# A change to a kernel

A Trainium2 kernel in raw Bass. Each change is traced through the code before it is run; then its result is given, and at the end why.

## The inputs

From the reference program:

~~~python
kernel_name = 'mk_cond_seq_d1_seqx_r4_e2ad25'
~~~

The reference program's inputs, by name, type and shape:

~~~text
x: float32 [2, 1024, 256]
itok_B_34_63: int32 [2]
fside_Bx16xSxS_0: float32 [2, 16, 1024, 1024]
mask_Bx1xSxS_bk0: bool [2, 1, 1024, 1024]
L0_cond_W_ada: float32 [256, 512]
L0_cond_b_ada: float32 [512]
L0_cond_Wq: float32 [256, 256]
L0_cond_bq: float32 [256]
L0_cond_Wk: float32 [256, 256]
L0_cond_bk: float32 [256]
L0_cond_Wv: float32 [256, 256]
L0_cond_bv: float32 [256]
L0_cond_Wo: float32 [256, 256]
L0_cond_bo: float32 [256]
L0_cond_W1: float32 [256, 1024]
L0_cond_b1: float32 [1024]
L0_cond_W2: float32 [1024, 256]
L0_cond_b2: float32 [256]
L0_cond_g2: float32 [256]
L0_cond_beta2: float32 [256]
~~~

## The kernel

This version passes the check below. Parts that the changes do not touch are left out, as marked.

~~~python
import math
from contextlib import ExitStack
import numpy as np
import concourse.bass as bass
from concourse import mybir
P = 128
B, S, D, H, F = 2, 1024, 256, 16, 1024
HD = D // H
U = B * H
T = S // P
DC = D // P
FC = F // P
GT = 4
GN = GT * P
NG = S // GN
# ... lines 16 to 19 left out
QUADS = 4
QW = S // QUADS
# ... lines 22 to 27 left out
EPS = 1e-5
MASKED = -3.0e38
NO_KEY = 1.5e38
# ... lines 31 to 37 stand in the diff
TWO_PI_3 = 2 * math.pi - TWO_PI_1 - TWO_PI_2
PI_BELOW = 3.1415925
F32 = mybir.dt.float32
# ... lines 41 to 46 left out
def layer_kernel(nc, a, out):
    q_parts = nc.dram_tensor("q_parts", (U, PARTS, HD, S), BF16, kind="Internal").ap()
    k_parts = nc.dram_tensor("k_parts", (U, PARTS, HD, S), BF16, kind="Internal").ap()
    x1_dram = nc.dram_tensor("x1_dram", (B, S, D), F32, kind="Internal").ap()
    ctx = ExitStack()
    with ctx:
        def sb(name, shape, dt=F32):
            return ctx.enter_context(nc.sbuf_tensor(name, shape, dt))
        def sem(name):
            return ctx.enter_context(nc.semaphore(name))
# ... lines 57 to 61 left out
        def as_row(name, n):
            return a[name].rearrange("(o n) -> o n", o=1).broadcast_to([P, n])
        def as_columns(name):
            return a[name].rearrange("(c p) -> p c", p=P)
# ... lines 66 to 68 left out
        def early_sb(name, shape, dt=F32):
            return early.enter_context(nc.sbuf_tensor(name, shape, dt))
        ident, ident_bf = sb("ident", [P, P]), sb("ident_bf", [P, P], BF16)
        v_all = sb("v_all", [P, U, T, HD])
        ctx_all = sb("ctx_all", [P, B, T, D])
        q_st = sb("q_st", [P, 2, S], BF16)
        k_st = sb("k_st", [P, 2, S], BF16)
        v_st = sb("v_st", [P, 2, T, VW])
        raw_ctx = sb("raw_ctx", [P, QW])
        neg_max = sb("neg_max", [P, 2, T])
        inv_sum = sb("inv_sum", [P, QW // P, QUADS])
        cols = sb("cols", [P, 2 * FC + 2 * DC])
        t_i, t_bf = sb("t_i", [P, B], I32), sb("t_bf", [P, B], BF16)
        w_o = early_sb("w_o", [P, DC, D])
        w_1 = early_sb("w_1", [P, DC, F])
        w_2 = early_sb("w_2", [P, FC, D])
# ... lines 85 to 90 stand in the diff
        taken = [0]
        def carve(*shape, dt=F32):
            n = int(np.prod(shape)) // {U8: 4, BF16: 2}.get(dt, 1)
# ... lines 94 to 103 left out
        def over(row, n):
            return row.rearrange("p (o k) -> p o k", o=1).broadcast_to([P, n, row.shape[-1]])
        x1 = ctx_all
        mask_u8 = [carve(T, S, dt=U8) for _ in range(B)]
        w_q, w_k, w_v = (carve(DC, D) for _ in range(3))
        w_ada = carve(DC, 2 * D)
        mod = carve(B, 2 * D)
# ... lines 111 to 115 left out
        b_v = carve(D)
        b_ada = carve(2 * D)
        small = carve(32)
        freqs, b_q, b_k, b_qs = small[:, 0:1], small[:, 1:3], small[:, 3:5], small[:, 5:7]
        t_f, t_q, t_hi, t_lo = small[:, 8:10], small[:, 10:12], small[:, 12:14], small[:, 14:16]
        angle, turns, silu, e_neg = small[:, 16:20], small[:, 20:24], small[:, 24:28], small[:, 28:32]
        stats = carve(B, T, 6)
        mean_var = carve(B, T, 2)
# ... lines 124 to 130 stand in the diff
        silu_ready, ada_ready = sem("silu_ready"), sem("ada_ready")
        var_ready, std_ready, x1_ready = sem("var_ready"), sem("std_ready"), sem("x1_ready")
        xT_ready, xT_saved = sem("xT_ready"), sem("xT_saved")
# ... lines 134 to 142 left out
        def load_bias(sp, u, t):
            sp.dma_start(ring[:, t, :], a["bias"][u, t * P:(t + 1) * P, :]).then_inc(bias_in[t], 16)
        def load_stacks(sp, u, parity):
            for src, dst, stack in ((q_parts, q_st, Q_STACK), (k_parts, k_st, K_STACK)):
                for slot, first, end in stack:
                    rows = slice(slot * HD, (slot + end - first) * HD)
                    sp.dma_start(dst[rows, parity, :], src[u, first:end, :, :].rearrange("a d s -> (a d) s"))\
                      .then_inc(stacks_in[parity], 16)
        def stored_parts(groups):
            return 16 * PARTS * groups
        def b_qk(n):
            return (b_qs, b_k)[n // DC][:, n % DC:n % DC + 1]
# ... lines 155 to 161 stand in the diff
        ffn_loads = [
            (w_o[:, :, :], as_chunks("Wo")), (w_1[:, :, :], as_chunks("W1")), (w_2[:, :, :], as_chunks("W2")),
            (b_1, as_columns("b1")),
            (g_2, as_columns("g2")), (beta_2, as_columns("beta2")),
        ]
        def project_v(pe, k):
            for i in range(2):
                pe.wait_ge(v_saved, 2 * k + i + 1)
                for j in range(2):
                    t = 2 * i + j
                    for kc in range(DC):
                        last = nc.tensor.matmul(banks[:, 4 + i, j * D:(j + 1) * D],
# ... lines 174 to 176 left out
        def save_v(dve, k):
            b, g = divmod(k, NG)
            for i in range(2):
                dve.wait_ge(v_ready, 2 * k + i + 1)
                kt = g * GT + 2 * i
                nc.vector.tensor_tensor(
                    v_all[:, b * H:(b + 1) * H, kt:kt + 2, :].rearrange("p h t d -> p t h d"),
                    banks[:, 4 + i, :].rearrange("p (t h d) -> p t h d", t=2, h=H),
                    over(b_v, 2).rearrange("p t (h d) -> p t h d", h=H),
                    ALU.add).then_inc(v_saved, 1)
        block = ctx.enter_context(nc.Block())
        @block.sync
        def _(sp):
            for dst, src in early_loads:
                sp.dma_start(dst, src, allow_slow_non_contiguous=True).then_inc(early_in, 16)
            sp.dma_start(w_ada, as_chunks("W_ada")).then_inc(w_ada_in, 16)
            for b in range(B):
                sp.dma_start(x1[:, b, :, :], a["x"][b, :, :].rearrange("(t p) d -> p t d", p=P))\
                  .then_inc(x_in_ready[b], 16)
                for dst, src in (const_loads if b == 0 else []):
                    sp.dma_start(dst, src, allow_slow_non_contiguous=True).then_inc(consts_in, 16)
            for b in range(B):
                sp.dma_start(mask_u8[b], a["mask"][b, :, :].rearrange("(t p) k -> p t k", p=P))\
# ... lines 200 to 208 stand in the diff
                if k + 1 < B * NG:
                    store_x1(k + 1)
                if k == NG:
                    for s in range(2):
                        for n in range(QK):
                            sp.wait_ge(parts_saved[s][n], stored_parts(NG // 2))
                    load_stacks(sp, 0, 0)
                    load_stacks(sp, 1, 1)
                for n in range(QK):
                    sp.wait_ge(part3_ready[b], QK * g + n + 1)
                    dst = (q_parts, k_parts)[n // DC]
                    first_head = b * H + (n % DC) * (H // DC)
                    for part in range(PARTS):
                        sp.dma_start(dst[first_head:first_head + H // DC, part, :, g * GN:(g + 1) * GN],
                                     qk_parts[k % 2][:, n, part, :]).then_inc(parts_saved[k % 2][n], 16)
        @block.gpsimd
        def _(pool):
# ... lines 226 to 231 left out
            pool.tensor_copy(ident_bf[:, :], ident[:, :]).then_inc(fixed_ready, 1)
            for dst, src in ffn_loads:
                pool.dma_start(dst, src, allow_slow_non_contiguous=True).then_inc(ffn_w_in, 16)
        @block.scalar
        def _(act):
# ... lines 237 to 240 left out
            def deviation(b):
                act.wait_ge(var_ready, b + 1)
                act.activation(rstd[:, b, :], mean_var[:, b, :, 1], ACT.Sqrt).then_inc(std_ready, 1)
# ... lines 244 to 247 left out
            act.activation(w_q, w_q, ACT.Copy, scale=HD ** -0.5).then_inc(w_q_scaled, 1)
            def copy_xT(k):
                act.wait_ge(xT_ready, k + 1)
                for c in range(DC):
                    act.activation(xT[k % 2][:, c, :], banks[:, c, :], ACT.Copy).then_inc(xT_saved, 1)
            def convert_mask(first, end):
                for i in range(first, min(end, T * B)):
                    if i % T == 0:
                        act.wait_ge(mask_in[i // T], 16)
                    act.activation(neg_mask[:, i // T, i % T, :], mask_u8[i // T][:, i % T, :], ACT.Copy,
                                   scale=MASKED).then_inc(mask_done, 1)
            def second_part(k, n):
                m = QK * k + n
                act.wait_ge(residue_ready, 2 + m + 1)
                act.activation(qk_parts[k % 2][:, n, 1, :], residue[m % RESIDUES], ACT.Copy)\
# ... lines 263 to 265 left out
            for k in range(B * NG):
                b, g = divmod(k, NG)
                for n in range(QK):
# ... lines 269 to 271 left out
                    act.activation(qk_parts[k % 2][:, n, 0, :], banks[:, 2 + n % 2, :], ACT.Identity,
# ... lines 273 to 285 left out
        def _(dve):
# ... lines 287 to 291 left out
            dve.sem_inc(residue_ready, 2)
            dve.sem_inc(v_saved, 2)
            dve.sem_inc(shifted, LEAD)
# ... lines 295 to 333 left out
            nc.vector.tensor_scalar(b_qs, b_q, HD ** -0.5, None, ALU.mult).then_inc(b_qs_ready, 1)
            variance(0)
            def modulate(k):
                b, g = divmod(k, NG)
                tiles = range(g * GT, (g + 1) * GT)
                if g == 0:
# ... lines 340 to 342 left out
                    step(nc.vector.tensor_tensor(mod[:, b, :], banks[:, 6 + b, :], b_ada, ALU.add))
                    step(nc.vector.tensor_scalar(mod[:, b, 0:D], mod[:, b, 0:D], 1.0, None, ALU.add))
                for t in tiles:
                    last = nc.vector.scalar_tensor_tensor(
                        x1[:, b, t, :], x1[:, b, t, :], mean_var[:, b, t, 0:1], mod[:, b, 0:D],
                        ALU.subtract, ALU.mult)
                step(last)
                for t in tiles:
                    last = nc.vector.scalar_tensor_tensor(
                        x1[:, b, t, :], x1[:, b, t, :], rstd[:, b, t:t + 1], mod[:, b, D:2 * D],
                        ALU.mult, ALU.add)
                last.then_inc(x1_ready, 1)
            def third_part(k, n):
                m = QK * k + n
                dve.wait_ge(part2_ready, m + 1)
                nc.vector.tensor_tensor(qk_parts[k % 2][:, n, 2, :], residue[m % RESIDUES],
                                        qk_parts[k % 2][:, n, 1, :], ALU.subtract).then_inc(part3_ready[0], 1)
            modulate(0)
            for k in range(B * NG):
                b, g = divmod(k, NG)
# ... lines 363 to 366 left out
                for n in range(QK):
                    m = QK * k + n
                    dve.wait_ge(part1_ready, m + 1)
                    if m >= RESIDUES:
                        b_free, n_free = divmod(m - RESIDUES, QK * NG)
                        dve.wait_ge(part3_ready[b_free], n_free + 1)
                    nc.vector.scalar_tensor_tensor(residue[m % RESIDUES], banks[:, 2 + n % 2, :], b_qk(n),
                                                   qk_parts[k % 2][:, n, 0, :], ALU.add, ALU.subtract)\
# ... lines 375 to 382 left out
        def _(pe):
            pe.sem_inc(xT_saved, DC)
            pe.wait_ge(silu_ready, 1)
            pe.wait_ge(w_ada_in, 16)
            for i in range(B):
                for c in range(DC):
                    last = nc.tensor.matmul(banks[:, 6 + i, :], silu_wide[:, c * B + i, :], w_ada[:, c, :],
# ... lines 390 to 392 left out
            def transpose_x1(k):
                b, g = divmod(k, NG)
                pe.wait_ge(x1_ready, k + 1)
                pe.wait_ge(xT_saved, DC * k + DC)
                for c in range(DC):
                    for i in range(GT):
                        last = nc.tensor.transpose(banks[:, c, i * P:(i + 1) * P],
                                                   x1[:, b, g * GT + i, c * P:(c + 1) * P], ident[:, :])
# ... lines 401 to 404 left out
            for k in range(B * NG):
                for n in range(QK):
                    w, c = (w_q, w_k)[n // DC], n % DC
                    pe.wait_ge(residue_ready, QK * k + n + 1)
                    for kc in range(DC):
                        if n == 0:
                            pe.wait_ge(xT_saved, DC + DC * k + kc + 1)
                        last = nc.tensor.matmul(banks[:, 2 + n % 2, :], w[:, kc, c * P:(c + 1) * P],
# ... lines 413 to 416 left out
                    project_v(pe, k)
        masked = sem("masked")
# ... lines 419 to 425 stand in the diff
        back_ready = sem("back_ready")
        inv_ready, ctx_stored = sem("inv_ready"), sem("ctx_stored")
# ... lines 428 to 436 stand in the diff
            act.activation(raw_ctx[:, :], banks[:, 6, 0:QW], ACT.Copy).then_inc(raw_saved, 1)
        def back(pe, u):
# ... lines 439 to 445 stand in the diff
            dve.wait_ge(back_ready, u + 2)
            nc.vector.reciprocal(inv_sum[:, :, :], out_back[:, :, :, HD]).then_inc(inv_ready, 1)
        def normalise(dve, u):
            dve.wait_ge(inv_ready, u + 1)
            dst = ctx_all[:, bass.ds(u // H, 1), :, bass.ds((u % H) * HD, HD)]\
                .rearrange("p o (j i) d -> p (o i) j d", i=QW // P)
            nc.vector.tensor_tensor(
                dst, out_back[:, :, :, 0:HD],
                inv_sum[:, :, :].rearrange("p i (j o) -> p i j o", o=1)
                .broadcast_to([P, QW // P, QUADS, HD]),
                ALU.mult).then_inc(ctx_stored, 1)
        def transpose_ctx(pe, k):
            b, g = divmod(k, NG)
            for c in range(DC):
                for i in range(GT):
                    last = nc.tensor.transpose(banks[:, DC * g + c, i * P:(i + 1) * P],
                                               ctx_all[:, b, g * GT + i, c * P:(c + 1) * P], ident[:, :])
# ... lines 463 to 469 left out
        def _(sp):
            def head(u, parity, ahead=True):
                for t in range(T):
                    sp.wait_ge(pt_ready[1], T + T * u - T + t + 1)
                    load_bias(sp, u, t)
                    if t == 5 and ahead:
                        sp.wait_ge(scores_ready, T * u)
                        load_stacks(sp, u + 1, 1 - parity)
            for s in range(2):
                for n in range(QK):
                    sp.wait_ge(parts_saved[s][n], stored_parts(NG * B // 2))
            head(1, 1)
            head_pairs(sp, 2, U - 2, head)
            head(U - 2, 0)
            head(U - 1, 1, ahead=False)
        @block.gpsimd
        def _(pool):
            def mask(u, t):
                pool.wait_ge(bias_in[t], 16 * u + 16)
                pool.tensor_tensor(
                    ring[:, t, :], ring[:, t, :],
                    neg_mask[:, bass.ds(u // H, 1), t, :].rearrange("p o k -> p (o k)"),
                    ALU.add).then_inc(masked, 1)
# ... lines 493 to 499 stand in the diff
                pool.wait_ge(part2_ready, m + 1)
                pool.tensor_tensor(qk_parts[k % 2][:, n, 2, :], residue[m % RESIDUES],
                                   qk_parts[k % 2][:, n, 1, :], ALU.subtract).then_inc(part3_ready[1], 1)
# ... lines 503 to 507 left out
            head_pairs(pool, H, U, head)
        @block.vector
        def _(dve):
            def shift(u, parity, t):
# ... lines 512 to 514 left out
                else:
                    in_ring = (masked, len(POOL_MASKED) * u + POOL_MASKED.index(t) + 1)
                wait_apart(dve, (scores_ready, T * u + t + 1), in_ring)
                nc.vector.tensor_tensor_reduce(
                    out=ring[:, t, :], in0=banks[:, s:s + 2, :].rearrange("p b n -> p (b n)"),
                    in1=ring[:, t, :], scale=-1.0, scalar=NO_KEY, op0=ALU.add, op1=ALU.min,
                    accum_out=neg_max[:, parity, t:t + 1]).then_inc(shifted, 1)
            def head(u, parity, normalises=True, ahead=True):
                for t in range(T):
                    if t == 0:
                        dve.wait_ge(pv_done, u + 1)
                    if t + LEAD < T:
# ... lines 527 to 542 stand in the diff
            head(0, 0, normalises=False)
            head(1, 1, normalises=False)
            head_pairs(dve, 2, U - 2, head)
            head(U - 2, 0)
            head(U - 1, 1, ahead=False)
            invert_sums(dve, U - 2)
            normalise(dve, U - 2)
        @block.scalar
        def _(act):
# ... lines 552 to 555 left out
            def head(u, parity, saves=True, ahead=True):
                for t in range(T):
# ... lines 558 to 561 left out
                    if t == 0:
                        act.wait_ge(pv_done, u + 1)
                        if saves:
                            save_raw(act, u - 2)
                    if t == 4:
                        act.activation(
                            v_st[:, parity, :, 0:HD],
                            v_all[:, bass.ds(u, 1), :, :].rearrange("p o t d -> p (o t) d"),
                            ACT.Copy).then_inc(v_staged, 1)
                    for half in range(2 if t in ACT_TILES else 1):
# ... lines 572 to 581 stand in the diff
            head_pairs(act, 2, U - 2, head)
            head(U - 2, 0)
            head(U - 1, 1, ahead=False)
            save_raw(act, U - 2)
        @block.tensor
        def _(pe):
            def scores(u, parity, t, b):
# ... lines 589 to 592 left out
                if t in PE_MASKED:
                    for c in range(S // 512):
                        nc.tensor.matmul(banks[:, s + c, :], ident_bf[:, :],
                                         neg_mask[:, b, t, c * 512:(c + 1) * 512], start=True, stop=False)
                for c in range(S // 512):
                    last = nc.tensor.matmul(banks[:, s + c, :], q_st[:, parity, t * P:(t + 1) * P],
# ... lines 599 to 613 stand in the diff
                                                   ring[:, t, kt * P:(kt + 1) * P], ident[:, :])
# ... lines 615 to 624 stand in the diff
                                            start=(kt == 0), stop=(kt == T - 1))
                if kt == T - 1:
                    last.then_inc(pv_done, 1)
            def head(u, parity, b, ahead=True, before=2):
                for t in range(T):
                    if t + LEAD < T:
# ... lines 631 to 638 stand in the diff
                        values(u - 1, 1 - parity, t)
            pe.sem_inc(pt_ready[1], T)
            pe.sem_inc(pv_done, 2)
            pe.sem_inc(back_ready, 1)
# ... lines 643 to 650 left out
            head(0, 0, 0, before=0)
# ... lines 652 to 654 left out
            head(1, 1, 0, before=1)
            head_pairs(pe, 2, H, lambda u, parity: head(u, parity, 0))
            pe.wait_ge(mask_done, T * B)
# ... lines 658 to 664 stand in the diff
            for k in range(NG):
                transpose_ctx(pe, k)
            for kt in range(T):
                values(U - 1, 1, kt)
        early.close()
        gated_1 = [sb(f"gated_1_{part}", [P, FC, GN], F32R) for part in ("hi", "lo")]
        gated_0_hi = sb("gated_0_hi", [P, FC, GN], F32R)
        w_o_hi, w_o_lo = sb("w_o_hi", [P, DC, D], F32R), sb("w_o_lo", [P, DC, D], F32R)
        w_1_hi, w_2_hi = sb("w_1_hi", [P, DC, F], F32R), sb("w_2_hi", [P, FC, D], F32R)
        w_1_lo, w_2_lo = sb("w_1_lo", [P, DC, F], F32R), sb("w_2_lo", [P, FC, D], F32R)
        hT_1 = [sb(f"hT_1_{part}", [P, NG * DC, GN], F32R) for part in ("hi", "lo")]
        sig = sb("sig", [P, 2, GN])
        unsplit = sb("unsplit", [P, STAGED, GN])
# ... lines 678 to 684 stand in the diff
        hT_hi, hT_lo = zip(hT_0, hT_1)
        ctxT_hi, ctxT_lo = hT_1
        x2 = v_all[:, :, :, :].rearrange("p u t d -> p (u t d)").rearrange("p (b t d) -> p b t d", b=B, t=T)
        xn = ctx_all
        rows_in = sem("rows_in")
        x1_back = [sem(f"x1_back{b}") for b in range(B)]
# ... lines 691 to 697 stand in the diff
        up_ready, sig_ready, gated_ready = sem("up_ready"), sem("sig_ready"), sem("gated_ready")
        gated_hi_ready, gated_split = sem("gated_hi_ready"), sem("gated_split")
        down_ready, x2_biased, y_ready = sem("down_ready"), sem("x2_biased"), sem("y_ready")
        stored, dve_step3, b_1s_ready = sem("stored"), sem("dve_step3"), sem("b_1s_ready")
# ... lines 702 to 707 stand in the diff
            return tensor[:, bass.ds(b, 1), first:first + n, :].rearrange("p o t d -> p (o t) d")
        @block.sync
        def _(sp):
            sp.wait_ge(x1_saved, 16 * NG * B)
            for b in range(B):
                sp.wait_ge(v_staged, H * (b + 1))
                sp.dma_start(x2[:, b, :, :], x1_dram[b, :, :].rearrange("(t p) d -> p t d", p=P))\
# ... lines 715 to 722 stand in the diff
                    sp.dma_start(out[b, g * GN:(g + 1) * GN, :].rearrange("(c p) d -> p c d", p=P),
                                 of_batch(x2, b, g * GT, GT)).then_inc(stored, 16)
# ... lines 725 to 738 stand in the diff
                        pool.wait_ge(gated_hi_ready, FC * NG * b + FC * g + f + 1)
# ... lines 740 to 760 stand in the diff
            act.wait_ge(masked, len(POOL_MASKED) * U)
            act.wait_ge(scores_ready, T * U)
            act.activation(w_o_hi[:, :, :], w_o[:, :, :], ACT.Copy).then_inc(w_hi_ready, 1)
            def copy_ctxT(k):
                act.wait_ge(ctxT_ready, k + 1)
                for c in range(DC):
                    i = DC * (k % NG) + c
                    act.activation(ctxT_hi[:, i, :], banks[:, i, :], ACT.Copy).then_inc(ctxT_hi_ready, 1)
            def deviation_x2(k):
                act.wait_ge(var3_ready, k + 1)
                act.activation(rstd3[:, GT * k:GT * (k + 1)], mean_var3[:, GT * k:GT * (k + 1), 1],
                               ACT.Sqrt).then_inc(std3_ready, 1)
            def normalise_x2(k):
                b = k // NG
                act.wait_ge(shift3_ready, k + 1)
                for t in range(GT * k, GT * (k + 1)):
                    last = act.activation(xn[:, b, t - b * T, :], x2[:, b, t - b * T, :], ACT.Identity,
                                          scale=rstd3[:, t:t + 1], bias=shift3[:, t:t + 1])
                last.then_inc(xn_ready, 1)
            def copy_hT(k):
                act.wait_ge(hT_ready, k + 1)
                for c in range(DC):
                    i = DC * (k % NG) + c
                    if k > 0:
                        act.wait_ge(hT_split, DC * (k - 1) + c + 1)
                    for dst in (unsplit[:, c, :], hT_hi[k // NG][:, i, :]):
                        last = act.activation(dst, banks[:, xn_bank(k, c), :], ACT.Identity,
                                              scale=g_2[:, c:c + 1], bias=beta_2[:, c:c + 1])
                    last.then_inc(hT_saved, 1)
            def split_weight(hi, w):
                act.activation(hi[:, :, :], w[:, :, :], ACT.Copy).then_inc(w_hi_ready, 1)
            def activate(b):
                for n in range(NG * FC + 1):
                    done = FC * NG * b + n
                    if n < NG * FC:
                        act.wait_ge(up_ready, done + 1)
                        act.wait_ge(gated_ready, UP_BANKS + done - 2 + 1)
                        act.activation(sig[:, n % 2, :], banks[:, n % UP_BANKS, :], ACT.Sigmoid, scale=1.702,
                                       bias=b_1s[:, n % FC:n % FC + 1]).then_inc(sig_ready, 1)
                    if n > 0:
                        g, f = divmod(n - 1, FC)
                        act.wait_ge(gated_ready, UP_BANKS + done)
# ... lines 803 to 819 stand in the diff
            copy_hT(1)
            act.wait_ge(b_1s_ready, 1)
            activate(0)
            deviation_x2(2)
            deviation_x2(3)
            normalise_x2(2)
            normalise_x2(3)
            act.activation(sig[:, 0, 0:1], ident[:, 0:1], ACT.Sigmoid)
            act.wait_ge(gated_split, STAGED + NG * FC)
            copy_hT(2)
            copy_hT(3)
            activate(1)
        @block.vector
        def _(dve):
# ... lines 834 to 838 left out
            def split_ctxT(k):
                for c in range(DC):
                    i = DC * (k % NG) + c
                    dve.wait_ge(ctxT_hi_ready, DC * k + c + 1)
                    nc.vector.tensor_tensor(ctxT_lo[:, i, :], banks[:, i, :], ctxT_hi[:, i, :].bitcast(F32),
# ... lines 844 to 854 stand in the diff
                    t = g * GT + 2 * i + c
                    last = nc.vector.bn_stats(stats3[:, b * T + t, :], x2[:, b, t, :])
                step(last)
            def variance_x2(k):
                for t in range(GT * k, GT * (k + 1)):
                    last = nc.vector.bn_aggr(mean_var3[:, t, :], stats3[:, t, :])
                step(last)
                variance = mean_var3[:, GT * k:GT * (k + 1), 1]
                nc.vector.tensor_scalar(variance, variance, EPS, None, ALU.add).then_inc(var3_ready, 1)
            def shift_x2(k):
                dve.wait_ge(std3_ready, k + 1)
                root = rstd3[:, GT * k:GT * (k + 1)]
                step(nc.vector.reciprocal(root, root))
                nc.vector.scalar_tensor_tensor(shift3[:, GT * k:GT * (k + 1)],
                                               mean_var3[:, GT * k:GT * (k + 1), 0], -1.0, root,
                                               ALU.mult, ALU.mult).then_inc(shift3_ready, 1)
            dve.sem_inc(gated_ready, UP_BANKS)
            dve.sem_inc(x2_ready, 4)
            dve.sem_inc(y_ready, 2)
            dve.wait_ge(w_hi_ready, 1)
            nc.vector.tensor_tensor(w_o_lo[:, :, :], w_o[:, :, :], w_o_hi[:, :, :].bitcast(F32), ALU.subtract)\
              .then_inc(w_o_split, 1)
            def split_hT(k):
                for c in range(DC):
                    i = DC * (k % NG) + c
                    dve.wait_ge(hT_saved, DC * k + c + 1)
                    nc.vector.tensor_tensor(hT_lo[k // NG][:, i, :], unsplit[:, c, :],
                                            hT_hi[k // NG][:, i, :].bitcast(F32), ALU.subtract)\
                      .then_inc(hT_split, 1)
            def gate(b, g, late_sums):
                for f in range(FC):
# ... lines 886 to 888 left out
                    nc.vector.scalar_tensor_tensor(unsplit[:, f % STAGED, :], banks[:, f % UP_BANKS, :],
                                                   b_1[:, f:f + 1], sig[:, f % 2, :],
                                                   ALU.add, ALU.mult).then_inc(gated_ready, 1)
                    if f in late_sums:
                        add_proj(NG + g, late_sums.index(f))
            def add_down(b, g):
                dve.wait_ge(x2_biased, NG * b + g + 1)
                for i in range(2):
                    dve.wait_ge(down_ready, 2 * NG * b + 2 * g + i + 1)
                    pair = x2[:, b, g * GT + 2 * i:g * GT + 2 * i + 2, :]
# ... lines 899 to 921 stand in the diff
            variance_x2(3)
            shift_x2(2)
# ... lines 924 to 928 left out
            dve.wait_ge(hT_split, DC * GROUPS)
# ... lines 930 to 934 left out
        def _(pe):
            def project(k, halves=range(2)):
                g = k % NG
                pe.wait_ge(ctxT_lo_ready, DC * k + DC)
                for i in halves:
                    pe.wait_ge(x2_ready, 2 * k + i + 1)
                    for j in range(2):
                        t = 2 * i + j
# ... lines 943 to 949 stand in the diff
                    last.then_inc(proj_ready, 1)
            def transpose_xn(k):
                b, g = divmod(k, NG)
                pe.wait_ge(xn_ready, k + 1)
                for c in range(DC):
                    for i in range(GT):
                        last = nc.tensor.transpose(banks[:, xn_bank(k, c), i * P:(i + 1) * P],
                                                   xn[:, b, g * GT + i, c * P:(c + 1) * P], ident[:, :])
                last.then_inc(hT_ready, 1)
            def up(b, g, blocks=range(FC)):
                pe.wait_ge(hT_split, DC * NG * b + DC * (g + 1))
                for f in blocks:
                    pe.wait_ge(gated_ready, FC * NG * b + FC * g + f + 1)
                    for n, (left, right) in enumerate(EXACT):
                        for kc in range(DC):
                            last = nc.tensor.matmul(
                                banks[:, f % UP_BANKS, :], (w_1_hi, w_1_lo)[left][:, kc, f * P:(f + 1) * P],
# ... lines 967 to 969 left out
            def down(b, g):
                pe.wait_ge(gated_split, STAGED + FC * NG * b + FC * g + FC)
                for i in range(2):
                    pe.wait_ge(y_ready, 2 * NG * b + 2 * g + i + 1)
                    for j in range(2):
                        t = 2 * i + j
                        for n, (left, right) in enumerate(EXACT):
                            for f in range(FC):
                                last = nc.tensor.matmul(
                                    banks[:, UP_BANKS + i, j * D:(j + 1) * D],
                                    (gated_hi[g], gated_lo[g])[left][:, f, t * P:(t + 1) * P],
                                    (w_2_hi, w_2_lo)[right][:, f, :],
# ... lines 982 to 999 stand in the diff
            transpose_xn(1)
            pe.wait_ge(ctxT_lo_ready, DC * GROUPS)
            up(0, 0, range(2, FC))
            pe.wait_ge(hT_saved, DC * NG)
            project(3)
            up(0, 1)
            pe.wait_ge(w_2_split, 1)
            pe.wait_ge(x2_ready, 4 + 2 * (NG + 1))
# ... lines 1008 to 1017 left out
_INS = {
    "x": "x", "itok": "itok_B_34_63", "bias": "fside_Bx16xSxS_0", "mask": "mask_Bx1xSxS_bk0",
    "W_ada": "L0_cond_W_ada", "b_ada": "L0_cond_b_ada", "Wq": "L0_cond_Wq", "bq": "L0_cond_bq",
    "Wk": "L0_cond_Wk", "bk": "L0_cond_bk", "Wv": "L0_cond_Wv", "bv": "L0_cond_bv", "Wo": "L0_cond_Wo",
    "bo": "L0_cond_bo", "W1": "L0_cond_W1", "b1": "L0_cond_b1", "W2": "L0_cond_W2", "b2": "L0_cond_b2",
    "g2": "L0_cond_g2", "beta2": "L0_cond_beta2",
}
def kernel(**inputs):
# ... lines 1026 to 1028 left out
    arrays["bias"] = arrays["bias"].reshape(U, S, S)
    arrays["mask"] = arrays["mask"].reshape(B, S, S)
    half = D // 2
    arrays["freqs"] = np.exp(np.arange(half, dtype=np.float32) * np.float32(-math.log(10000.0) / (half - 1)))
    arrays["ident"] = np.eye(P, dtype=np.float32)
# ... lines 1034 to 1036 left out
    out = nc.dram_tensor("out_x", (B, S, D), F32, kind="ExternalOutput").ap()
# ... lines 1038 to 1040 left out
~~~

## The check

Each version is built for the chip and then run in the instruction-level simulator with its race detector on. The run must end, and the outputs must be finite and agree with the reference within bounds. A version can fail by a data race, a semaphore race, a deadlock, NaN or inf, wrong values, a read of memory that it has not written, or a refusal by the build. The simulator fills memory that was never written with NaN and refuses most reads of bytes that still belong to an earlier tile.

## Change 1, to the kernel above

~~~diff
--- before.py
+++ after.py
@@ -31,7 +31,9 @@
 PE_MASKED = (6,)
 POOL_MASKED = [t for t in range(T) if t not in PE_MASKED]
 ACT_TILES = (2, 5)
-FAR_TILES = (3, 5, 7)
+PT_BANKS = (4, 5, 7)
+ACT_SAVES = [(t, half) for t in range(T) for half in range(2 if t in ACT_TILES else 1)]
+DVE_SAVES = [(t, 1) for t in range(T) if t not in ACT_TILES]
 MAGIC = 1.5 * 2.0**23
 TWO_PI_1 = 6.28125
 TWO_PI_2 = round((2 * math.pi - TWO_PI_1) * 2**20) / 2**20
@@ -85,6 +87,7 @@
         neg_mask = early_sb("neg_mask", [P, B, T, S], BF16)
         ring = early_sb("ring", [P, T, S])
         big = early_sb("big", [P, 2, T, S])
+        x1_b_o, b_o_row = early_sb("x1_b_o", [P, GT, D]), early_sb("b_o_row", [P, D])
         odd_parts = early_sb("odd_parts", [P, QK, PARTS, GN], BF16)
         banks = ctx.enter_context(nc.psum_tensor("banks", [P, 8, 512], F32))
         big_words = big[:, :, :, :].rearrange("p a t s -> p (a t s)")
@@ -124,7 +127,7 @@
         rstd = carve(B, T)
         consts_in, w_in, ffn_w_in = sem("consts_in"), sem("w_in"), sem("ffn_w_in")
         x_in_ready = [sem(f"x_in_ready{b}") for b in range(B)]
-        x1_saved = sem("x1_saved")
+        x1_b_o_ready, x1_saved = sem("x1_b_o_ready"), sem("x1_saved")
         early_in, w_ada_in = sem("early_in"), sem("w_ada_in")
         mask_in, mask_done = [sem(f"mask_in{b}") for b in range(B)], sem("mask_done")
         angle_ready, sin_ready, en_ready = sem("angle_ready"), sem("sin_ready"), sem("en_ready")
@@ -155,7 +158,7 @@
         early_loads = [(t_i[:, :], as_row("itok", B)), (freqs, a["freqs"].rearrange("(p o) -> p o", o=1))]
         const_loads = [
             (ident[:, :], a["ident"]), (b_ada, as_row("b_ada", 2 * D)), (b_q, as_columns("bq")),
-            (b_k, as_columns("bk")), (b_v, as_row("bv", D)),
+            (b_k, as_columns("bk")), (b_v, as_row("bv", D)), (b_o_row[:, :], as_row("bo", D)),
         ]
         b_1, b_1s = cols[:, 0:FC], cols[:, FC:2 * FC]
         g_2, beta_2 = cols[:, 2 * FC:2 * FC + DC], cols[:, 2 * FC + DC:]
@@ -200,9 +203,9 @@
                   .then_inc(mask_in[b], 16)
             def store_x1(k):
                 b, g = divmod(k, NG)
-                sp.wait_ge(x1_ready, k + 1)
+                sp.wait_ge(x1_b_o_ready, k + 1)
                 sp.dma_start(x1_dram[b, g * GN:(g + 1) * GN, :].rearrange("(c p) d -> p c d", p=P),
-                             x1[:, b, g * GT:(g + 1) * GT, :]).then_inc(x1_saved, 16)
+                             x1_b_o[:, :, :]).then_inc(x1_saved, 16)
             store_x1(0)
             for k in range(B * NG):
                 b, g = divmod(k, NG)
@@ -419,7 +422,7 @@
         scores_ready = sem("scores_ready")
         probs_ready = sem("probs_ready")
         pt_ready = [sem(f"pt_ready{i}") for i in range(2)]
-        pt_saved = [sem(f"pt_saved{i}") for i in range(2)]
+        act_saved, dve_saved = sem("act_saved"), sem("dve_saved")
         v_staged = sem("v_staged")
         pv_done = sem("pv_done")
         raw_saved = sem("raw_saved")
@@ -428,9 +431,18 @@
         pts = [big[:, i, :, :] for i in range(2)]
         HALF = T // 2
         ctxT_ready = sem("ctxT_ready")
-        out_back = banks[:, 7, 0:QW].rearrange("p (i j w) -> p i j w", i=QW // P, j=QUADS)
+        out_back = banks[:, 6, 0:QW].rearrange("p (i j w) -> p i j w", i=QW // P, j=QUADS)
         def pt_bank(half, t):
-            return 4 if half == 0 else 7 if t in FAR_TILES else 5
+            return PT_BANKS[(2 * t + half) % 3]
+        def wait_half_saved(pe, u, t, half):
+            saves, saved = (ACT_SAVES, act_saved) if (t, half) in ACT_SAVES else (DVE_SAVES, dve_saved)
+            pe.wait_ge(saved, len(saves) * (u + 1) + saves.index((t, half)) + 1)
+        def wait_bank_free(pe, u, t, half):
+            if 2 * t + half >= 3:
+                wait_half_saved(pe, u, *divmod(2 * t + half - 3, 2))
+            else:
+                last = max(g for g in range(2 * T) if g % 3 == 2 * t + half)
+                wait_half_saved(pe, u - 1, *divmod(last, 2))
         def save_raw(act, u):
             act.wait_ge(pv_done, u + 3)
             act.wait_ge(back_ready, u + 1)
@@ -439,7 +451,7 @@
             pe.wait_ge(raw_saved, u + 2)
             pe.wait_ge(ctx_stored, u + 1)
             for i in range(QW // P):
-                last = nc.tensor.transpose(banks[:, 7, i * P:(i + 1) * P],
+                last = nc.tensor.transpose(banks[:, 6, i * P:(i + 1) * P],
                                            raw_ctx[:, i * P:(i + 1) * P], ident[:, :])
             last.then_inc(back_ready, 1)
         def invert_sums(dve, u):
@@ -493,7 +505,13 @@
             def head(u, parity):
                 for t in POOL_MASKED:
                     mask(u, t)
-            pool.wait_ge(x1_ready, B * NG)
+            for i in range(B * NG):
+                b, g = divmod(i, NG)
+                pool.wait_ge(x1_ready, i + 1)
+                if i > 0:
+                    pool.wait_ge(x1_saved, 16 * i)
+                pool.tensor_tensor(x1_b_o[:, :, :], x1[:, b, g * GT:(g + 1) * GT, :], over(b_o_row[:, :], GT),
+                                   ALU.add).then_inc(x1_b_o_ready, 1)
             pool.wait_ge(mask_done, T)
             for m in range(QK * NG, QK * NG * B):
                 k, n = divmod(m, QK)
@@ -527,16 +545,18 @@
                         shift(u, parity, t + LEAD)
                     elif ahead:
                         shift(u + 1, 1 - parity, t + LEAD - T)
+                    if t == 0 and normalises:
+                        invert_sums(dve, u - 2)
                     if t not in ACT_TILES:
                         dve.wait_ge(pt_ready[1], T + T * u + t + 1)
                         nc.vector.tensor_copy(pts[parity][:, HALF:T, t * P:(t + 1) * P],
                                               banks[:, pt_bank(1, t), :].rearrange("p (k q) -> p k q", k=HALF))\
-                          .then_inc(pt_saved[1], 1)
-                    if t == 1 and normalises:
-                        invert_sums(dve, u - 2)
+                          .then_inc(dve_saved, 1)
+                    if t == 0 and normalises:
                         normalise(dve, u - 2)
             dve.wait_ge(x1_saved, 16 * NG * B)
             dve.sem_inc(ctx_stored, 1)
+            dve.sem_inc(dve_saved, len(DVE_SAVES))
             for t in range(LEAD):
                 shift(0, 0, t)
             save_v(dve, B * NG - 1)
@@ -572,10 +592,9 @@
                         act.wait_ge(pt_ready[half], T * half + T * u + t + 1)
                         act.activation(pts[parity][:, half * HALF:(half + 1) * HALF, t * P:(t + 1) * P],
                                        banks[:, pt_bank(half, t), :].rearrange("p (k q) -> p k q", k=HALF),
-                                       ACT.Copy).then_inc(pt_saved[half], 1)
+                                       ACT.Copy).then_inc(act_saved, 1)
             act.sem_inc(raw_saved, 1)
-            for i in range(2):
-                act.sem_inc(pt_saved[i], 1)
+            act.sem_inc(act_saved, len(ACT_SAVES))
             exponentials(0, 0, 0)
             head(0, 0, saves=False)
             head(1, 1, saves=False)
@@ -599,15 +618,10 @@
                                             k_st[:, parity, c * 512:(c + 1) * 512],
                                             start=t not in PE_MASKED, stop=True)
                 last.then_inc(scores_ready, 1)
-            def transposes(u, t, normalises):
+            def transposes(u, t):
                 pe.wait_ge(probs_ready, T * u + t + 1)
                 for half in range(2):
-                    if half == 1 and t in FAR_TILES:
-                        pe.wait_ge(pt_saved[half], T * u + t)
-                        if t == FAR_TILES[0] and normalises:
-                            pe.wait_ge(ctx_stored, u)
-                    else:
-                        pe.wait_ge(pt_saved[half], T * u + t + 1)
+                    wait_bank_free(pe, u, t, half)
                     for k in range(HALF):
                         kt = half * HALF + k
                         last = nc.tensor.transpose(banks[:, pt_bank(half, t), k * P:(k + 1) * P],
@@ -615,10 +629,11 @@
                     last.then_inc(pt_ready[half], 1)
             def values(u, parity, kt):
                 if kt == 0:
-                    for half in range(2):
-                        pe.wait_ge(pt_saved[half], T * u + T + 1)
+                    pe.wait_ge(act_saved, len(ACT_SAVES) * (u + 2))
+                    pe.wait_ge(dve_saved, len(DVE_SAVES) * (u + 2))
                     pe.wait_ge(v_staged, u + 1)
                     pe.wait_ge(raw_saved, u + 1)
+                    pe.wait_ge(ctx_stored, u + 1)
                 for j in range(QUADS):
                     last = nc.tensor.matmul(banks[VW * j:VW * (j + 1), 6, 0:QW], v_st[:, parity, kt, :],
                                             pts[parity][:, kt, j * QW:(j + 1) * QW],
@@ -631,8 +646,8 @@
                         scores(u, parity, t + LEAD, b)
                     elif ahead:
                         scores(u + 1, 1 - parity, t + LEAD - T, b)
-                    transposes(u, t, before >= 2)
-                    if t == 1 and before >= 2:
+                    transposes(u, t)
+                    if t == 0 and before >= 2:
                         back(pe, u - 2)
                     if before >= 1 and t % 2:
                         values(u - 1, 1 - parity, t - 1)
@@ -658,7 +673,6 @@
             head_pairs(pe, H, U - 2, lambda u, parity: head(u, parity, 1))
             head(U - 2, 0, 1)
             head(U - 1, 1, 1, ahead=False)
-            pe.wait_ge(pt_saved[1], T * U + 1)
             back(pe, U - 2)
             pe.wait_ge(shifted, LEAD + T * U)
             pe.wait_ge(ctx_stored, 1 + H)
@@ -678,7 +692,7 @@
         hT_0 = [sb(f"hT_0_{part}", [P, NG * DC, GN], F32R) for part in ("hi", "lo")]
         gated_0 = [gated_0_hi, sb("gated_0_lo", [P, FC, GN], F32R)]
         spare = sb("spare", [P, GN])
-        b_o, b_2 = sb("b_o", [P, D])[:, :], sb("b_2", [P, D])[:, :]
+        b_2 = sb("b_2", [P, D])[:, :]
         stats3, mean_var3 = sb("stats3", [P, B * T, 6]), sb("mean_var3", [P, B * T, 2])
         rstd3, shift3 = sb("rstd3", [P, B * T]), sb("shift3", [P, B * T])
         gated_hi, gated_lo = zip(gated_0, gated_1)
@@ -691,7 +705,7 @@
         w_hi_ready, w_o_split, w_1_split, w_2_split = (sem(n) for n in ("w_hi_ready", "w_o_split", "w_1_split",
                                                                         "w_2_split"))
         ctxT_hi_ready, ctxT_lo_ready = sem("ctxT_hi_ready"), sem("ctxT_lo_ready")
-        x1_biased, proj_ready, x2_ready = sem("x1_biased"), sem("proj_ready"), sem("x2_ready")
+        proj_ready, x2_ready = sem("proj_ready"), sem("x2_ready")
         var3_ready, std3_ready, shift3_ready = sem("var3_ready"), sem("std3_ready"), sem("shift3_ready")
         xn_ready = sem("xn_ready")
         hT_ready, hT_saved, hT_split = sem("hT_ready"), sem("hT_saved"), sem("hT_split")
@@ -702,6 +716,8 @@
         GROUPS = B * NG
         UP_BANKS = 4
         EXACT = ((0, 0), (0, 1), (1, 0))
+        def proj_bank(g, i):
+            return (4, 5, 7, 6)[2 * g + i]
         def xn_bank(k, c):
             return (0, 6, 0, 2)[k] + c
         def of_batch(tensor, b, first, n):
@@ -715,8 +731,7 @@
                   .then_inc(x1_back[b], 16)
             sp.wait_ge(scores_ready, T * U)
             sp.wait_ge(masked, len(POOL_MASKED) * U)
-            for dst, name in ((b_o, "bo"), (b_2, "b2")):
-                sp.dma_start(dst, as_row(name, D)).then_inc(rows_in, 16)
+            sp.dma_start(b_2, as_row("b2", D)).then_inc(rows_in, 16)
             with sp.Fori(0, B) as b:
                 for g in range(NG):
                     sp.wait_ge(y_ready, 2 + 2 * NG * b + 2 * g + 2)
@@ -725,14 +740,10 @@
             sp.wait_ge(stored, 16 * B * NG)
         @block.gpsimd
         def _(pool):
-            pool.wait_ge(rows_in, 2 * 16)
-            def add_rows(k, row, done):
+            def add_b_2(k):
                 x2_g = x2[:, k // NG, (k % NG) * GT:(k % NG + 1) * GT, :]
-                pool.tensor_tensor(x2_g, x2_g, over(row, GT), ALU.add).then_inc(done, 1)
-            def bias_x1(b):
-                pool.wait_ge(x1_back[b], 16)
-                for g in range(NG):
-                    add_rows(NG * b + g, b_o, x1_biased)
+                pool.wait_ge(xn_ready, k + 1)
+                pool.tensor_tensor(x2_g, x2_g, over(b_2, GT), ALU.add).then_inc(x2_biased, 1)
             def split_gated(b):
                 for g in range(NG):
                     for f in range(FC):
@@ -740,21 +751,19 @@
                         pool.tensor_tensor(gated_lo[g][:, f, :], unsplit[:, f % STAGED, :],
                                            gated_hi[g][:, f, :].bitcast(F32), ALU.subtract)\
                             .then_inc(gated_split, 1)
-            bias_x1(0)
             pool.wait_ge(pt_ready[1], T + T * U)
             pool.wait_ge(w_hi_ready, 2)
+            pool.tensor_tensor(w_2_lo[:, :, :], w_2[:, :, :], w_2_hi[:, :, :].bitcast(F32), ALU.subtract)\
+                .then_inc(w_2_split, 1)
+            pool.wait_ge(w_hi_ready, 3)
             pool.tensor_tensor(w_1_lo[:, :, :], w_1[:, :, :], w_1_hi[:, :, :].bitcast(F32), ALU.subtract)\
                 .then_inc(w_1_split, 1)
-            pool.wait_ge(w_hi_ready, 3)
-            pool.tensor_tensor(w_2_lo[:, :, :], w_2[:, :, :], w_2_hi[:, :, :].bitcast(F32), ALU.subtract)\
-                .then_inc(w_2_split, 1)
-            bias_x1(1)
+            pool.wait_ge(rows_in, 16)
             pool.sem_inc(gated_split, STAGED)
             for b in range(B):
                 split_gated(b)
                 for k in range(NG * b, NG * (b + 1)):
-                    pool.wait_ge(xn_ready, k + 1)
-                    add_rows(k, b_2, x2_biased)
+                    add_b_2(k)
         @block.scalar
         def _(act):
             act.wait_ge(ffn_w_in, 16 * len(ffn_loads))
@@ -803,17 +812,17 @@
                         act.activation(gated_hi[g][:, f, :], unsplit[:, f % STAGED, :], ACT.Copy)\
                            .then_inc(gated_hi_ready, 1)
             act.sem_inc(sig_ready, 2)
-            split_weight(w_1_hi, w_1)
-            act.activation(rstd3[:, 0:1], ident[:, 0:1], ACT.Sqrt)
+            split_weight(w_2_hi, w_2)
             copy_ctxT(0)
             copy_ctxT(1)
-            split_weight(w_2_hi, w_2)
+            split_weight(w_1_hi, w_1)
             save_raw(act, U - 1)
-            copy_ctxT(2)
+            act.activation(sig[:, 1, 0:1], ident[:, 0:1], ACT.Sqrt)
             deviation_x2(0)
             normalise_x2(0)
+            copy_ctxT(2)
+            copy_hT(0)
             copy_ctxT(3)
-            copy_hT(0)
             deviation_x2(1)
             act.activation(sig[:, 0, 0:1], ident[:, 0:1], ACT.Sigmoid)
             normalise_x2(1)
@@ -844,11 +853,11 @@
                                             ALU.subtract).then_inc(ctxT_lo_ready, 1)
             def add_proj(k, i):
                 b, g = divmod(k, NG)
-                dve.wait_ge(x1_biased, k + 1)
+                dve.wait_ge(x1_back[b], 16)
                 dve.wait_ge(proj_ready, 2 * k + i + 1)
                 pair = x2[:, b, g * GT + 2 * i:g * GT + 2 * i + 2, :]
                 nc.vector.tensor_tensor(
-                    pair, banks[:, 4 + 2 * g + i, :].rearrange("p (c d) -> p c d", c=2), pair,
+                    pair, banks[:, proj_bank(g, i), :].rearrange("p (c d) -> p c d", c=2), pair,
                     ALU.add).then_inc(x2_ready, 1)
                 dve.wait_ge(x2_ready, 4 + 2 * k + i + 1)
                 for c in range(2):
@@ -899,23 +908,23 @@
                     nc.vector.tensor_tensor(
                         pair, banks[:, UP_BANKS + i, :].rearrange("p (c d) -> p c d", c=2), pair,
                         ALU.add).then_inc(y_ready, 1)
+            nc.vector.tensor_scalar(b_1s, b_1, 1.702, None, ALU.mult).then_inc(b_1s_ready, 1)
             split_ctxT(0)
             split_ctxT(1)
+            add_proj(0, 0)
             invert_sums(dve, U - 1)
             normalise(dve, U - 1)
-            for i in range(2):
-                add_proj(0, i)
+            add_proj(0, 1)
             variance_x2(0)
             shift_x2(0)
-            split_ctxT(2)
             for i in range(2):
                 add_proj(1, i)
+            split_ctxT(2)
             variance_x2(1)
             split_hT(0)
             shift_x2(1)
             split_ctxT(3)
             split_hT(1)
-            nc.vector.tensor_scalar(b_1s, b_1, 1.702, None, ALU.mult).then_inc(b_1s_ready, 1)
             gate(0, 0, (3, 6))
             gate(0, 1, (3, 6))
             variance_x2(2)
@@ -943,7 +952,7 @@
                         for n, (left, right) in enumerate(EXACT):
                             for kc in range(DC):
                                 last = nc.tensor.matmul(
-                                    banks[:, 4 + 2 * g + i, j * D:(j + 1) * D],
+                                    banks[:, proj_bank(g, i), j * D:(j + 1) * D],
                                     (ctxT_hi, ctxT_lo)[left][:, DC * g + kc, t * P:(t + 1) * P],
                                     (w_o_hi, w_o_lo)[right][:, kc, :],
                                     start=(n == 0 and kc == 0), stop=(n == len(EXACT) - 1 and kc == DC - 1))
@@ -982,18 +991,17 @@
                                     start=(n == 0 and f == 0),
                                     stop=(n == len(EXACT) - 1 and f == FC - 1))
                     last.then_inc(down_ready, 1)
-            back(pe, U - 1)
             pe.wait_ge(w_o_split, 1)
             project(0)
+            back(pe, U - 1)
+            project(1, (0,))
             pe.wait_ge(raw_saved, 1 + U)
             pe.wait_ge(ctx_stored, 1 + U)
-            pe.wait_ge(ctxT_lo_ready, DC * NG)
+            project(1, (1,))
             transpose_ctx(pe, 2)
-            project(1)
             transpose_ctx(pe, 3)
-            project(2, (0,))
             transpose_xn(0)
-            project(2, (1,))
+            project(2)
             pe.wait_ge(w_1_split, 1)
             up(0, 0, range(2))
             pe.wait_ge(x2_ready, 4 + 2 * NG)
~~~

### Trace

1. The diff in order.
- Constants: `PT_BANKS` (4, 5, 7), `ACT_SAVES`, `DVE_SAVES` replace `FAR_TILES`.
- New early buffers `x1_b_o` (4 KiB) and `b_o_row` (1 KiB) after `big`.
- Semaphore `x1_b_o_ready`; `bo` joins `const_loads`; `store_x1` stores `x1_b_o`; Pool fills it.
- `act_saved`, `dve_saved` replace `pt_saved`; `out_back` and `back` move from bank 7 to bank 6; `wait_bank_free` is new.
- DVE, ACT and PE heads: back, invert and normalise move to t = 0; `values` also waits on `ctx_stored`.
- Final phase: `b_o` and `x1_biased` go; `proj_bank` = 4, 5, 7, 6; weight splits are reordered; ACT, DVE and PE sequences are reordered.

2. Space. Early bytes per partition: w_o 2048, w_1 8192, w_2 8192, neg_mask 32768, ring 32768, big 65536, odd_parts 12288 (QK 4, PARTS 3 taken), sum 161792. Printed permanent buffers: 512+256+16384+16384+4096+4096+2048 (VW 32)+1024+64+32+80+12 = 44988. The total with the added 5120 is 211900, against about 208 KiB. It fits by about 1 KiB, on the printed allocations.

3. Bias path. Can Pool overwrite `x1_b_o` while a store reads it? Pool waits `x1_saved, 16 * i` before fill i, and only i stores can exist by then, so full increments mean all have landed. Sync waits `x1_b_o_ready, k + 1`. Sync issues `store_x1(3)` at k = 2 before waiting for batch 1's part 3, so Pool's loop ends before it is needed there. Both operands are in SBUF, legal for Pool. The wait covering `b_o_row`'s load would be in left-out lines. DVE waits `x1_saved, 16 * NG * B` before ctx writes reuse x1, which covers Pool's reads too.

4. Rotating transpose banks. `ACT_SAVES` has 10 entries, `DVE_SAVES` 6. With g = 2t + half, slot g waits for slot g - 3. For g = 0, the last slot in the same bank is 15 = (7,1): `dve_saved >= 6*u + 6`. At u = 0 that is 6, met by `sem_inc(dve_saved, 6)`. g = 1 waits for 13 = (6,1), g = 2 for 14 = (7,0) at `10*u + 10`. At u = 5, g = 8 = (4,0) waits for g = 5 = (2,1), an ACT save, `10*6 + 3 + 1`. Counts agree, and each semaphore has one incrementing engine. `save_v(B * NG - 1)` follows the seed and still reads banks 4 and 5; what orders PE there is in left-out lines, and `pt_saved` did not.

5. Bank 6 sharing. In head u, PE runs `back(u-2)` at t = 0, after `raw_saved >= u` (seed 1 plus u - 1 saves). DVE inverts at `back_ready >= u`, then normalises to `ctx_stored = u`. `values(u-1, kt=0)` at t = 1 waits `ctx_stored, u`. First trip, u = 2: `values(1)` needs 2, and seed 1 plus normalise(0) gives 2. Could this deadlock? ACT's `save_raw(u-2)` needs `pv_done >= u + 1`, completed in head u - 1. DVE's invert waits on PE's t = 0 work, and that depends on saves of head u - 1. Closed on the printed lines. At the tail, `back(U-2)` needs `raw_saved >= U`, given by ACT's final `save_raw(U-2)`.

6. Late addresses over early ones. From the early base: w_2_hi 61440–69632 lies in ring slots 2 to 4; ACT has already saved (7,0), so PE has read them. w_2_lo 77824–86016 covers ring slot 7 and the first 2048 bytes of `pts[0]`. Pool waits `pt_ready[1], T + T * U`, after PE's transposes of slot 7, and `values(U-2, kt=0)` preceded those. The Trainium skill states that matmuls complete in program order, so this closes. `w_hi_ready` 2 is now w_2 and 3 is w_1, matching Pool's order.

7. Final DVE and PE order. PE: `project(0)` in banks 4, 5; `back(U-1)` bank 6; `project(1, (0,))` bank 7; waits `ctx_stored, 1 + U`; `project(1, (1,))` bank 6. DVE: `add_proj(0, 0)` needs `proj_ready >= 1`, then invert and normalise. No cycle. The removed `ctxT_lo_ready, DC * NG` equals 4, and `project(1)` itself waits `DC * 1 + DC` = 4, so banks 0 to 3 are free before `transpose_ctx(pe, 2)`.

8. Next, banks 0 and 1. `transpose_ctx(pe, 2)`: divmod(2, 2) gives g = 0, so `banks[:, DC * g + c` is banks 0 and 1. Their readers are ACT's `copy_ctxT(2)`, `activation(ctxT_hi[:, i, :], banks[:, i, :]` with i = 0, 1, and DVE's `split_ctxT(2)`, `banks[:, i, :]` with i = 0, 1. Now PE runs `transpose_ctx(pe, 3)` (banks 2, 3), then `transpose_xn(0)`. `xn_bank(0, c)` is `(0, 6, 0, 2)[0] + c`: banks 0 and 1 again. What holds `transpose_xn(0)` back until those readers finish?

9. The only wait in it is `pe.wait_ge(xn_ready, k + 1)`, that is 1. That increment comes from `normalise_x2(0)`. ACT's new order is `deviation_x2(0)`, `normalise_x2(0)`, `copy_ctxT(2)`, `copy_hT(0)`. So `xn_ready` reaches 1 before `copy_ctxT(2)` starts. DVE orders it no better: `shift_x2(0)` feeds `normalise_x2(0)`, while `split_ctxT(2)` comes after `shift_x2(0)` and both `add_proj(1, i)`.

10. Before the change, `project(2, (0,))` stood ahead of `transpose_xn(0)`. It waits `ctxT_lo_ready, DC * k + DC` = 6, so both columns of `split_ctxT(2)` were done. Now `project(2)` follows the transposes, and that wait arrives too late. The tail of `transpose_ctx` is left out; `project(2)`'s own wait on this data is behind.

11. Schedule: once ACT signals `xn_ready`, PE writes banks 0 and 1 while ACT begins `copy_ctxT(2)` on bank 0. DVE's split of the same banks is later still. The Trainium skill's PSUM page says a TensorE write and a ScalarE or VectorE read of one bank and quadrant are not arbitrated: a collision raises an error and readers get wrong data. Even without a cycle overlap, the group 2 context would be replaced by xn's transpose.

12. Remaining places. `transpose_xn(1)` uses banks 6, 7 after `xn_ready >= 2`, which follows both `add_proj(1, i)` reads. `project(2)` in banks 4, 5 waits `x2_ready` 5 and 6, fine. The b_2 row at the start of the old `b_o` space can reuse `x1_b_o`'s bytes only after `x1_saved`, waited on by Sync first.

13. Weighing: the attention loop closes on its counts. The unordered reuse of banks 0 and 1 between `transpose_xn(0)` and `copy_ctxT(2)`/`split_ctxT(2)` follows from printed lines on every schedule. Wrong values would come with it, but the race detector should report the PSUM access first.

Verdict before the run: it fails with a data race (chance of passing: 5 in 100).

### Result

The version failed with a data race.

~~~text
PsumBankConflict: PSUM bank conflict (core 0): PE WRITE(banks) and the earlier Activation READ(banks) both use PSUM bank 0, partitions 0-31, and nothing orders them: the earlier instruction is Activation instruction #724 and engine PE is only synchronized with Activation instructions through #723.
Prior Instruction I-3711 : ACT Activation wait:S[ctxT_ready]>=3 out=[dt.float32r@hT_1_hi_set:[[2048, 128], [1, 512]]] in=[dt.float32@banks_set:[[4096, 128], [1, 512]], 0, 1, 0] func=ActivationFunctionType.Copy  update:S[ctxT_hi_ready]++1
Current Instruction I-4265 :  PE Matmult wait:S[xn_ready]>=1 out=[dt.float32@banks_set:[[4096, 128], [1, 128]]] in=[dt.float32@ident_set:[[128, 128], [1, 128]], dt.float32@ctx_all_set:[[4096, 128], [1, 128]]] start_tensor_calc=True stop_tensor_calc=True is_transpose=True tile_size=(128, 128) tile_position=(0, 0) 
~~~

## Trying a fix

Steps 8 to 11 found it: the PE write under `xn_ready` 1 is `transpose_xn(0)`; the Activation read under `ctxT_ready` 3, #724, is `copy_ctxT(2)` on bank 0. A wait for `ctxT_lo_ready` 6 covers both banks' ACT and DVE readers and keeps the new order.

~~~diff
--- before.py
+++ after.py
@@ -1001,4 +1001,5 @@
             transpose_ctx(pe, 2)
             transpose_ctx(pe, 3)
+            pe.wait_ge(ctxT_lo_ready, DC * (NG + 1))
             transpose_xn(0)
             project(2)
~~~

`split_ctxT` waits for `ctxT_hi_ready` column by column, so `ctxT_lo_ready` at 6 puts `copy_ctxT(2)` and both DVE reads before the transpose. A cycle is the new risk: `split_ctxT(2)` needs `add_proj(1, 1)`, fed by the earlier `project(1, (1,))`, and `copy_ctxT(2)`, which precedes `copy_hT(0)`; neither needs `transpose_xn(0)`. Banks 6 and 7 and the later waits close on printed lines. A later hidden fault in left-out lines remains possible. Chance of passing: 88 in 100.

The patched version failed with a data race.

~~~text
RaceCondition: Single-core race (core 0)
WRITE(unsplit) without proper synchronization with prior op READ(unsplit) which is DVE instruction #934, but this WRITE is only synchronized with DVE instructions through #931.
Prior Instruction I-4008 : DVE TensorTensor wait:S[hT_saved]>=3 out=[dt.float32r@hT_0_lo_set+1024:[[2048, 128], [1, 512]]] in=[dt.float32@unsplit_set:[[2048, 128], [1, 512]], dt.float32@hT_0_hi_set+1024:[[2048, 128], [1, 512]]] op=AluOpType.subtract  update:S[hT_split]++1
[cut]
~~~

### A second try, on top of the first

The first try cured bank 0; a fault it hid now shows. The message, cut before the writer, names DVE's #934: `hT_saved` 3 makes it `split_hT(1)`, c = 0, reading `unsplit[:, 0, :]`. The next write there is DVE's `gate(0, 0, ...)` at f = 0. Its ordering likely comes through `sig_ready`, in left-out lines: ACT knows DVE to `shift_x2(1)`, counted back as #931, since `up` for f = 0 waits only `hT_split` 2. Before, ACT took `b_1s_ready` after `split_hT(1)`; moving `b_1s` ahead of `split_ctxT(0)` lost that. Column c = 1 against f = 1 has the same gap. DVE must wait for both splits: `hT_split` 4 before `gate(0, 0, ...)`, which keeps `b_1s` early. Batch 1 already has `dve.wait_ge(hT_split, DC * GROUPS)`.

~~~diff
--- before.py
+++ after.py
@@ -926,4 +926,5 @@
             split_ctxT(3)
             split_hT(1)
+            dve.wait_ge(hT_split, DC * NG)
             gate(0, 0, (3, 6))
             gate(0, 1, (3, 6))
~~~

`hT_split` reaches 4 only when both columns of `split_hT(1)` have completed, so the first two gate writes follow the reads of `unsplit`. DVE alone raises it, and groups 2 and 3 come after the wait, so the count is exact. No cycle arises: `split_hT(1)` needs `copy_hT(1)`, not any gate. If the cut writer is another instruction, or `b_1s_ready` carried one more ordering, the run still fails. Chance of passing: 85 in 100.

The patched version passed the check.

The pass shows both orders restored and, by its success, supports `gate` as the writer; the route through `sig_ready` stays a guess at left-out lines. It was not run on a chip. "waits only `hT_split` 2" is false: `up` also waits `gated_ready` 1, but DVE's early seed of `UP_BANKS` meets that count, so the argument stands. The first try's "the later waits close on printed lines" was too wide: the waits in `gate` are in left-out lines. The two waits together remove both reported faults; for f = 0 a count of 3 would do, and f = 1 needs 4.

## Why change 1 failed

The deciding rule comes from the Trainium skill's PSUM page: two engines on one bank and quadrant must be ordered. Before the change, the wait inside `project(2, (0,))` covered both readers. A run on a chip would be exposed too: overlap raises `PSUM_COLLISION` and spoils the reads, and a late read gets transposed xn. The second fault's rule: in this check, DVE's queue order alone does not order its write after its own earlier read. Whether a chip would meet this second fault is not shown: VectorE's queue is strict FIFO, and `split_hT(1)` at c = 1 stands between the read and the write, so there the second wait may only satisfy the check.

The trace in hindsight. Steps 8 to 10 decided the first fault. The first message confirms the ACT pair on bank 0; it does not name the DVE pair with `split_ctxT(2)`, which rests on the code. No step looked at `gate`'s writes to `unsplit` after the `b_1s` line was moved away from in front of it; the second run showed that gap.

Step 6 is false in "covers ring slot 7 and the first 2048 bytes of `pts[0]`": 77824–86016 also takes the last 2048 bytes of slot 6, which ends at 79872. The same `pt_ready[1]` wait covers it. Step 1 wrongly lists ACT's head among those where calls move to t = 0: the diff changes only its save counter.

Step 2 took values for VW, QK and PARTS; step 3 left `b_o_row`'s load wait, step 4 the `save_v` order, to left-out lines. Step 12 places `b_2` without the left-out STAGED. The patched version's build settles the space doubt, and its pass raised no fault at the other places.

To carry over. When a change reorders calls that share a PSUM bank, find for each new bank writer the wait, or chain of waits, that covers every reader of the previous contents, and check whether part of it sat inside a call that was moved behind the writer. When an instruction that signals is moved earlier, check also which later accesses its signal had been ordering.
